# A change to a kernel

A Trainium2 kernel in Tile. Each change is traced through the code before it is run; then its result is given, and at the end why.

## The kernel

This version passes the check below. Parts that the changes do not touch are left out, as marked.

~~~python
# ... lines 1 to 4 stand in the diff
from concourse.masks import make_identity
from concourse._compat import with_exitstack
F32 = mybir.dt.float32
I32 = mybir.dt.int32
BF16 = mybir.dt.bfloat16
AF = mybir.ActivationFunctionType
ALU = mybir.AluOpType
AX = mybir.AxisListType
P = 128
H = 16
DH = 8
HG = 4
NG = H // HG
GB = 4
# ... lines 19 to 24 stand in the diff
    tc: tile.TileContext,
    x: bass.AP,
    ctxT: bass.AP,
    mask: bass.AP,
    wqT: bass.AP, wkT: bass.AP, wvT: bass.AP, wffT: bass.AP, bff: bass.AP,
    cqT: bass.AP, bq: bass.AP, ckT: bass.AP, bk: bass.AP,
    cvT: bass.AP, bv: bass.AP, coT: bass.AP, bo: bass.AP,
    wp: bass.AP, wpT: bass.AP, sim: bass.AP, temperature: bass.AP,
    w1: bass.AP,
    b1: bass.AP,
    w2: bass.AP,
    b2: bass.AP,
    out: bass.AP,
):
    nc = tc.nc
    B, S, D = x.shape
    S2 = ctxT.shape[2]
    E, _, F = w1.shape
    NFC = F // P
    NGRP = B // GB
    T = GB * S
    const = ctx.enter_context(tc.tile_pool(name="const", bufs=1))
    xs = []
    for g in range(NGRP):
        t = const.tile([P, GB, D], F32, tag=f"xs{g}", name=f"xs{g}")
        nc.sync.dma_start(t, x[g * GB : (g + 1) * GB].rearrange("b t d -> t b d"))
        xs.append(t)
    def load(src, shape, name, eng=None):
        t = const.tile(shape, F32, tag=name, name=name)
        (eng or nc.scalar).dma_start(t, src)
        return t
    wq_s, wk_s, wv_s, wff_s, cq_s, ck_s, cv_s, co_s, wp_s, wpT_s = (
        load(w, [P, D], n)
        for w, n in (
            (wqT, "wq_s"), (wkT, "wk_s"), (wvT, "wv_s"), (wffT, "wff_s"), (cqT, "cq_s"),
            (ckT, "ck_s"), (cvT, "cv_s"), (coT, "co_s"), (wp, "wp_s"), (wpT, "wpT_s"),
        )
    )
    bq_s = load(bq.rearrange("(p o) -> p o", o=1), [P, 1], "bq_s")
    bk_s = load(bk.rearrange("(p o) -> p o", o=1), [P, 1], "bk_s")
    bff_s = load(bff.partition_broadcast(P), [P, D], "bff_s")
    bv_s = load(bv.partition_broadcast(P), [P, D], "bv_s")
# ... lines 67 to 79 stand in the diff
    nc.gpsimd.iota(ioi, pattern=[[1, E]], base=-E, channel_multiplier=0)
    iom = const.tile([P, E], F32, tag="iom", name="iom")
    nc.gpsimd.tensor_copy(iom, ioi)
    ones_w = const.tile([P, HG, 32 + DH], F32, tag="ones_w", name="ones_w")
    nc.gpsimd.memset(ones_w, 0.0)
    nc.gpsimd.memset(ones_w[:, :, 0:DH], 1.0)
    bqs_s = const.tile([P, 1], F32, tag="bqs_s", name="bqs_s")
# ... lines 87 to 92 stand in the diff
    rstd = const.tile([P, B], F32, tag="rstd", name="rstd")
    work = ctx.enter_context(tc.tile_pool(name="work", bufs=2))
    def stats(g):
        for b in range(GB):
# ... lines 97 to 115 stand in the diff
                xn[:, b, :], xs[g][:, b, :], stat[:, i, 0:1], rstd[:, i : i + 1],
                ALU.subtract, ALU.mult,
            )
        return xn
    def add_row(g, row):
        nc.gpsimd.tensor_tensor(
            xs[g], xs[g], row.unsqueeze(1).to_broadcast([P, GB, D]), ALU.add
        )
    def transposed(psum, src, dst):
        tp = psum.tile([P, GB, P], F32, tag="mm", name="tp")
# ... lines 126 to 131 stand in the diff
        with (
            tc.tile_pool(name="heads", bufs=1) as heads,
            tc.tile_pool(name="grp", bufs=2) as grp,
            tc.tile_pool(name="unit", bufs=8) as unit,
            tc.tile_pool(name="rows", bufs=3, space=bass.MemoryType.DRAM) as dram,
# ... lines 137 to 143 stand in the diff
                t = heads.tile([P, GB * NG, HG, 32 + DH], F32, tag=f"vm{n}", name=f"vm{n}")
                nc.gpsimd.memset(t, 0.0)
                vms.append(t)
            last = heads.tile([P, NG], F32, tag="last", name="last")
            nc.gpsimd.memset(last, 1.0)
            for sign in (1, -1):
                nc.gpsimd.affine_select(
                    out=last, in_=last, compare_op=ALU.is_ge, fill=0.0, base=-31 * sign,
                    pattern=[[-32 * sign, NG]], channel_multiplier=sign,
                )
            one = heads.tile([P, 1], F32, tag="one", name="one")
            nc.vector.tensor_reduce(one, last, AX.X, ALU.add)
            qhs, khs = [], []
            for n in range(3):
                t = heads.tile([P, HG, GB, S], F32, tag=f"kh{n}", name=f"kh{n}")
                nc.vector.tensor_copy(
                    t.rearrange("p r b t -> p (r b t)"), one.to_broadcast([P, HG * GB * S])
                )
                khs.append(t)
                t = heads.tile([P, HG, GB, S], F32, tag=f"qh{n}", name=f"qh{n}")
                nc.vector.memset(t, 0.0)
                qhs.append(t)
            G = [dict() for _ in jobs]
            def loads(n):
                if n >= len(jobs) or not jobs[n][0]:
                    return
# ... lines 170 to 176 stand in the diff
                cross, g = jobs[n]
                v = G[n]
                K = S2 if cross else S
                wq_, wk_, wv_ = (cq_s, ck_s, cv_s) if cross else (wq_s, wk_s, wv_s)
                scale = float(DH) ** -0.5 if cross else float(D) ** -0.5
                def norm():
                    loads(n + 1)
                    if not cross:
                        stats(g)
                        root(g)
                    v["xn"] = normalised(g)
                    add_row(g, bo_s if cross else bff_s)
                    if cross:
                        v["bias"] = grp.tile([P, GB, S2], BF16, tag="bias", name="bias", bufs=3)
                        nc.gpsimd.tensor_scalar(
# ... lines 192 to 198 stand in the diff
                    nc.scalar.dma_start(d, t)
                    src = d.rearrange("(c r d) x -> c d r x", r=HG, d=DH)
                    for c in range(NG):
                        nc.sync.dma_start(
                            heads[32 * c : 32 * c + DH].rearrange("p r b t -> p r (b t)")[
                                :, :, 0 : GB * K
                            ],
                            src[c],
                        )
# ... lines 208 to 214 stand in the diff
                        nc.scalar.activation(qT, pq, AF.Copy, scale=scale)
                    v["qh"] = qhs[n % 3]
                    spread(qT, S, v["qh"])
                def key():
# ... lines 219 to 225 stand in the diff
                        nc.scalar.copy(kT, pk)
                    spread(kT, K, khs[n % 3])
                    v["kh"] = khs[n % 3].rearrange("p r b t -> p r (b t)")[:, :, 0 : GB * K]
                    v["kh"] = v["kh"].rearrange("p r (b t) -> p r b t", t=K)
                def value():
                    pv = ps_m.tile([P, GB, D], F32, tag="mm", name="pv")
                    for b in range(GB):
                        src = v["ctx"][:, b, :] if cross else v["xnT"][:, b * S : (b + 1) * S]
                        nc.tensor.matmul(pv[:K, b, :], src, wv_, start=True, stop=True)
                    v["v"] = vms[n % 3]
                    dst = v["v"][:K, :, :, 0:DH]
                    got = pv[:K].rearrange("p b (q j d) -> p (b q) j d", j=HG, d=DH)
                    if cross:
                        row4 = bv_s[:K].rearrange("p (q j d) -> p q j d", j=HG, d=DH)
                        for b in range(GB):
                            at = slice(b * NG, (b + 1) * NG)
                            nc.vector.tensor_tensor(dst[:, at], got[:, at], row4, ALU.add)
                    else:
                        nc.scalar.copy(dst, got)
                return [norm, trans, query, key, value]
            def score_tiles(a, far, t, near):
                tiles = []
                for x, y in zip(far, near):
                    if a is not None:
                        n, b = divmod(a, GB)
                        v = G[n]
                        K = S2 if jobs[n][0] else S
                        ps = ps_s.tile([P, HG, K], F32, tag="s", name="ps")
                        v["ps", b, x] = ps
                        rows = slice(32 * x, 32 * x + 31)
                        tiles.append((v, b, rows, ps, "qh", "kh"))
                    if t is not None:
                        n, b = divmod(t, GB)
                        v = G[n]
                        K = S2 if jobs[n][0] else S
                        pt = ps_t.tile([P, HG, S], F32, tag="t", name="pt")
                        v["pt", b, y] = pt
                        rows = slice(32 * y, 32 * y + 32)
                        tiles.append((v, b, rows, pt[:K], "kh", "qh"))
                for r in range(HG):
                    for v, b, rows, pt, still, moving in tiles:
                        nc.tensor.matmul(
                            pt[:, r, :], v[still][rows, r, b, :], v[moving][rows, r, b, :],
                            start="bias" not in v or r == 0, stop="bias" not in v,
                        )
                for v, b, rows, pt, still, moving in tiles:
                    if "bias" in v:
                        one = (v["bias"][:, b, :], ident_b)
                        left, right = one if still == "kh" else one[::-1]
                        K = right.shape[-1]
                        nc.tensor.matmul(
                            pt, left, right.unsqueeze(1).to_broadcast([P, HG, K]),
                            start=False, stop=True,
                        )
            def maxima(i, c):
                n, b = divmod(i, GB)
                v = G[n]
                if b % 2 == 0 and c == 0:
                    v["m", b // 2] = unit.tile([P, NG, HG, 2], F32, tag="m", name="m", bufs=3)
                nc.vector.tensor_reduce(
                    v["m", b // 2][:, c, :, b % 2], v.pop(("ps", b, c)), AX.X, ALU.max,
                    negate=True,
                )
            def turn(n, p):
                v = G[n]
                m = v.pop(("m", p)).rearrange("p c r b -> p (c r b)")
                R = NG * HG * 2
                pm = ps_m.tile([P, P], F32, tag="mm", name="pm")
                nc.tensor.transpose(pm[:R], m, ident)
                mt = unit.tile([P, P], F32, tag="mt", name="mt", bufs=3)
                nc.scalar.copy(mt[:R], pm[:R])
                md = dram.tile([R, P], F32, tag="md", name="md")
                nc.scalar.dma_start(md, mt[:R])
                nc.sync.dma_start(
                    v["qh"][31::32, :, 2 * p : 2 * p + 2, :].rearrange("p r b q -> p r (b q)"),
                    md.rearrange("(c r b) q -> c r (b q)", c=NG, b=2),
                )
            def exps(i, c):
                n, b = divmod(i, GB)
                v = G[n]
                K = S2 if jobs[n][0] else S
                pt = v.pop(("pt", b, c))
                e = unit.tile([P, HG, P], F32, tag="e", name="e")
                nc.scalar.activation(e[:K], pt[:K], AF.Exp)
                v["e", b, c] = e
            def values(i, sums):
                n, b = divmod(i, GB)
                v = G[n]
                K = S2 if jobs[n][0] else S
                if b % 2 == 0 and not sums:
                    v["o"] = ps_o.tile([P, 2, 2, S], F32, tag="o", name="po")
                po = v["o"][:, int(sums), b % 2, :]
                for j in range(HG):
                    for c in range(NG):
                        w = ones_w[:K] if sums else v["v"][:K, b * NG + c]
                        w = w.rearrange("p j w -> p (j w)")
                        nc.tensor.matmul(
                            po[32 * c : 32 * c + 32, :],
                            w[:, 32 * j : 32 * j + 32], v["e", b, c][:K, j, :],
# ... lines 325 to 337 stand in the diff
                wo_ = co_s if cross else wff_s
# ... lines 339 to 345 stand in the diff
                if p == 1:
# ... lines 347 to 356 stand in the diff
            for s in range(NB + LAG + 3):
                a, t, z = s, s - LAG, s - LAG - 1
                if s % GB == 2 and s // GB + 2 < len(jobs):
                    todo += prologue(s // GB + 2)
                if s == GB:
                    load_experts()
                do_a, do_t = a < NB, t in range(NB)
                for half in range(2):
                    far = (0, 1) if half == 0 else (2, 3)
                    near = (2, 3) if half == 0 else (0, 1)
                    score_tiles(a if do_a else None, far, t if do_t else None, near)
                    for x, y in zip(far, near):
                        if do_a:
                            maxima(a, x)
                        if do_t:
                            exps(t, y)
                    if z in range(NB):
                        values(z, half == 1)
# ... lines 375 to 525 stand in the diff
    L0_xattn_Wq, L0_xattn_bq, L0_xattn_Wk, L0_xattn_bk,
    L0_xattn_Wv, L0_xattn_bv, L0_xattn_Wo, L0_xattn_bo,
    L0_ffn_Wp, L0_ffn_sim_matrix, L0_ffn_temperature,
    L0_ffn_W1, L0_ffn_b1, L0_ffn_W2, L0_ffn_b2,
):
    import numpy as _np
    import concourse.bacc as _bacc
    import concourse.tile as _tile
    from concourse import mybir as _mybir
    from concourse.bass_utils import run_bass_kernel_spmd as _run
    b1 = _np.asarray(L0_ffn_b1)
    ins = {
        "x": x,
        "ctxT": _np.asarray(ctx_1024).transpose(2, 0, 1),
        "mask": mask_BxSxS2_if1,
        "wqT": _np.asarray(L0_attn_Wq).T,
        "wkT": _np.asarray(L0_attn_Wk).T,
        "wvT": _np.asarray(L0_attn_Wv).T,
        "wffT": _np.asarray(L0_attn_Wff).T,
        "bff": L0_attn_bff,
        "cqT": _np.asarray(L0_xattn_Wq).T,
        "bq": L0_xattn_bq,
        "ckT": _np.asarray(L0_xattn_Wk).T,
        "bk": L0_xattn_bk,
        "cvT": _np.asarray(L0_xattn_Wv).T,
        "bv": L0_xattn_bv,
        "coT": _np.asarray(L0_xattn_Wo).T,
        "bo": L0_xattn_bo,
        "wp": L0_ffn_Wp,
        "wpT": _np.asarray(L0_ffn_Wp).T,
        "sim": L0_ffn_sim_matrix,
        "temperature": _np.asarray(L0_ffn_temperature).reshape(1),
        "w1": L0_ffn_W1,
        "b1": b1.reshape(-1, 128).T,
        "w2": L0_ffn_W2,
        "b2": L0_ffn_b2,
# ... lines 562 to 564 left out
    for name, a in ins.items():
        a = _np.ascontiguousarray(a)
        arrays[f"in_{name}_dram"] = a
        args[name] = nc.dram_tensor(
            f"in_{name}_dram", a.shape, _mybir.dt.from_np(a.dtype), kind="ExternalInput"
        ).ap()
    args["out"] = nc.dram_tensor(
        "out_0_dram", tuple(_np.shape(x)), _mybir.dt.float32, kind="ExternalOutput"
# ... lines 573 to 577 left out
~~~

## The check

Each version is built for the chip and then run in the instruction-level simulator with its race detector on. The run must end, and the outputs must be finite and agree with the reference within bounds. A version can fail by a data race, a semaphore race, a deadlock, NaN or inf, wrong values, a read of memory that it has not written, or a refusal by the build. The simulator fills memory that was never written with NaN and refuses most reads of bytes that still belong to an earlier tile. Tile gives a tile its slot at its first write; tiles of one tag take their slots in the order in which the code first writes them, while other ready work may be reordered; a deadlock over slots is found when the kernel is built.

## Change 1, to the kernel above

~~~diff
--- before.py
+++ after.py
@@ -1,4 +1,4 @@
-from contextlib import ExitStack
+from contextlib import ExitStack, nullcontext
 import concourse.bass as bass
 import concourse.tile as tile
 from concourse import mybir
@@ -19,6 +19,8 @@
 EPS = 1e-5
 NEG = -(2.0 ** 100)
 LAG = 4
+TILE = 256
+SPLIT = 11
 @with_exitstack
 def decoder_layer(
     ctx: ExitStack,
@@ -67,13 +69,21 @@
     bo_s = load(bo.partition_broadcast(P), [P, D], "bo_s")
     sim_s = load(sim, [E, D], "sim_s")
     tmp_s = load(temperature.partition_broadcast(E), [E, 1], "tmp_s")
-    b1_s = load(b1, [P, E * NFC], "b1_s")
-    b2_s = load(b2, [E, D], "b2_s")
-    w1_s = const.tile([P, E, F], F32, tag="w1_s", name="w1_s")
-    w2_s = const.tile([P, E * NFC, D], F32, tag="w2_s", name="w2_s")
+    WF = 2 * F
+    WE = WF + NFC + D
+    we_s = const.tile([P, E, WE], F32, tag="we_s", name="we_s")
     def load_experts():
-        nc.gpsimd.dma_start(w1_s, w1.rearrange("e d f -> d e f"))
-        nc.gpsimd.dma_start(w2_s, w2.rearrange("e (c f) d -> f (e c) d", f=P))
+        for e in range(E):
+            nc.sync.dma_start(we_s[:, e, 0:F], w1[e])
+            nc.sync.dma_start(
+                we_s[:, e, F:WF].rearrange("p (c d) -> p c d", d=D),
+                w2[e].rearrange("(c f) d -> f c d", f=P),
+            )
+        nc.sync.dma_start(
+            we_s[:, :, WF : WF + NFC], b1.rearrange("p (e c) -> p e c", e=E)
+        )
+        for e in range(E):
+            nc.sync.dma_start(we_s[:, e, WF + NFC :], b2[e].partition_broadcast(P))
     ident = const.tile([P, P], F32, tag="ident", name="ident")
     make_identity(nc, ident)
     ioi = const.tile([P, E], I32, tag="ioi", name="ioi")
@@ -87,6 +97,23 @@
     nc.scalar.activation(bqs_s, bq_s, AF.Copy, scale=float(DH) ** -0.5)
     ident_b = const.tile([P, P], BF16, tag="ident_b", name="ident_b")
     nc.vector.tensor_copy(ident_b, ident)
+    ones_f = const.tile([P, P], F32, tag="ones_f", name="ones_f")
+    nc.gpsimd.memset(ones_f, 1.0)
+    tri = const.tile([P, P], F32, tag="tri", name="tri")
+    nc.gpsimd.affine_select(
+        out=tri, in_=ones_f, compare_op=ALU.is_ge, fill=0.0, base=-1,
+        pattern=[[1, P]], channel_multiplier=-1,
+    )
+    low = const.tile([P, E, E], F32, tag="low", name="low")
+    nc.gpsimd.affine_select(
+        out=low, in_=ones_f[:, : E * E].rearrange("p (e f) -> p e f", f=E),
+        compare_op=ALU.is_ge, fill=0.0, base=0, pattern=[[1, E], [-1, E]], channel_multiplier=0,
+    )
+    MAXT = B * S // TILE
+    tid = const.tile([P, 64], F32, tag="tid", name="tid")
+    tii = const.tile([P, 64], I32, tag="tii", name="tii")
+    nc.gpsimd.iota(tii, pattern=[[1, 64]], base=0, channel_multiplier=0)
+    nc.gpsimd.tensor_copy(tid, tii)
     half_s = const.tile([P, GB], F32, tag="half_s", name="half_s")
     nc.gpsimd.memset(half_s, -0.5)
     stat = const.tile([P, B, 2], F32, tag="stat", name="stat")
@@ -97,19 +124,20 @@
             st = work.tile([P, nc.vector.BN_STATS_DIM], F32, tag="st", name="st", bufs=4)
             nc.vector.bn_stats(st, xs[g][:, b, :])
             nc.vector.bn_aggr(stat[:, g * GB + b, :], st)
-    def root(g):
-        at = slice(g * GB, (g + 1) * GB)
-        v = work.tile([P, GB], F32, tag="var", name="var")
-        t = work.tile([P, GB], F32, tag="newton", name="newton")
-        r = rstd[:, at]
-        nc.gpsimd.tensor_scalar(v, stat[:, at, 1], EPS, None, ALU.add)
-        nc.gpsimd.tensor_tensor(r, v, half_s, ALU.pow)
+    def inverse_root(r, v):
+        t = work.tile([P, GB], F32, tag="newton", name="newton")[: v.shape[0], : v.shape[1]]
+        nc.gpsimd.tensor_tensor(r, v, half_s[: v.shape[0], : v.shape[1]], ALU.pow)
         nc.gpsimd.tensor_tensor(t, r, r, ALU.mult)
         nc.gpsimd.tensor_tensor(t, t, v, ALU.mult)
         nc.gpsimd.tensor_scalar(t, t, -0.5, 1.5, ALU.mult, ALU.add)
         nc.gpsimd.tensor_tensor(r, r, t, ALU.mult)
-    def normalised(g):
-        xn = work.tile([P, GB, D], F32, tag="xn", name="xn")
+    def root(g):
+        at = slice(g * GB, (g + 1) * GB)
+        v = work.tile([P, GB], F32, tag="var", name="var")
+        nc.gpsimd.tensor_scalar(v, stat[:, at, 1], EPS, None, ALU.add)
+        inverse_root(rstd[:, at], v)
+    def normalised(g, tag="xn", bufs=1):
+        xn = work.tile([P, GB, D], F32, tag=tag, name=tag, bufs=bufs)
         for b in range(GB):
             i = g * GB + b
             nc.gpsimd.tensor_scalar(
@@ -126,6 +154,247 @@
         for b in range(GB):
             nc.tensor.transpose(tp[:, b, :], src[:, b, :], ident)
         nc.scalar.copy(dst, tp.rearrange("p b t -> p (b t)"))
+    ps_m = ctx.enter_context(tc.tile_pool(name="ps_m", bufs=2, space=bass.MemoryType.PSUM))
+    hp = ctx.enter_context(tc.tile_pool(name="hp", bufs=1))
+    big = ctx.enter_context(tc.tile_pool(name="big", bufs=1, space=bass.MemoryType.DRAM))
+    prob = const.tile([P, B, 2], F32, tag="prob", name="prob")
+    slot = const.tile([P, B, 2], I32, tag="slot", name="slot")
+    slot_f = const.tile([P, B, 2], F32, tag="slot_f", name="slot_f")
+    back = const.tile([P, B, 2], I32, tag="back", name="back")
+    zero_s = const.tile([P, TILE // P, D], F32, tag="zero_s", name="zero_s")
+    nc.vector.memset(zero_s, 0.0)
+    class Part:
+        def __init__(self, n, first, last):
+            self.n, self.first, self.last = n, first, last
+            self.rows = (last - first) * T
+            self.full = 2 * self.rows // TILE
+            self.tiles = self.full + E - 1
+            assert self.rows % TILE == 0 and self.tiles <= 64
+            self.step = self.rows + TILE
+            size = E * self.step + (E - 1) * TILE
+            self.x = big.tile([size, D], F32, tag=f"xr{n}", name=f"xr{n}")
+            self.y = big.tile([self.tiles * TILE, D], F32, tag=f"yr{n}", name=f"yr{n}")
+            self.base = const.tile([P, E], F32, tag=f"base{n}", name=f"base{n}")
+            nc.gpsimd.tensor_scalar(self.base, tid[:, :E], float(self.step), None, ALU.mult)
+            self.seen = None
+            self.scatters, self.stores = [], []
+            for n in range(E - 1):
+                at = E * self.step + n * TILE
+                nc.sync.dma_start(
+                    self.x[at : at + TILE, :].rearrange("(h p) d -> p h d", p=P), zero_s
+                )
+    parts = [Part(0, 0, SPLIT), Part(1, SPLIT, NGRP)]
+    gT = const.tile([P, E], F32, tag="gT", name="gT")
+    def gate_weights():
+        sq = work.tile([E, D], F32, tag="sq", name="sq", bufs=1)
+        sn = work.tile([E, 1], F32, tag="sn", name="sn", bufs=1)
+        rn = work.tile([E, 1], F32, tag="rn", name="rn", bufs=1)
+        nc.scalar.activation(sq, sim_s, AF.Square, accum_out=sn)
+        nc.gpsimd.tensor_scalar(sn, sn, 1e-24, None, ALU.max)
+        inverse_root(rn, sn)
+        nc.vector.reciprocal(sn, tmp_s)
+        nc.gpsimd.tensor_tensor(rn, rn, sn, ALU.mult)
+        nc.gpsimd.tensor_scalar(sq, sim_s, rn, None, ALU.mult)
+        pt = ps_m.tile([P, E], F32, tag="mm", name="pt")
+        nc.tensor.transpose(pt, sq, ident[:E, :E])
+        snT = work.tile([P, E], F32, tag="snT", name="snT", bufs=1)
+        nc.vector.tensor_copy(snT, pt)
+        pg = ps_m.tile([P, E], F32, tag="mm", name="pg")
+        nc.tensor.matmul(pg, wp_s, snT, start=True, stop=True)
+        nc.vector.tensor_copy(gT, pg)
+    def route(g):
+        part = parts[g >= SPLIT]
+        v = {}
+        at = slice(g * GB, (g + 1) * GB)
+        full = [P, GB, E]
+        def over_e(t):
+            return t.unsqueeze(2).to_broadcast(full)
+        def tiny(name, shape=(P, GB, E)):
+            return hp.tile(list(shape), F32, tag=name, name=name)
+        def trans():
+            v["xn"] = normalised(g, "x3", 2)
+            v["xT"] = hp.tile([P, T], F32, tag="x3T", name="x3T")
+            transposed(ps_m, v["xn"], v["xT"])
+        def project():
+            pp = ps_m.tile([P, GB, D], F32, tag="mm", name="pp")
+            for b in range(GB):
+                nc.tensor.matmul(
+                    pp[:, b, :], v["xT"][:, b * S : (b + 1) * S], wpT_s, start=True, stop=True
+                )
+            ssq = tiny("ssq", (P, GB))
+            for b in range(GB):
+                junk = work.tile([P, D], F32, tag="junk", name="junk", bufs=1)
+                nc.scalar.activation(
+                    junk, pp[:, b, :], AF.Square, accum_out=ssq[:, b : b + 1]
+                )
+            nc.gpsimd.tensor_scalar(ssq, ssq, 1e-24, None, ALU.max)
+            v["rn"] = tiny("rnorm", (P, GB))
+            inverse_root(v["rn"], ssq)
+        def choose():
+            pg = ps_m.tile(full, F32, tag="mm", name="pg")
+            for b in range(GB):
+                nc.tensor.matmul(
+                    pg[:, b, :], v["xT"][:, b * S : (b + 1) * S], gT, start=True, stop=True
+                )
+            gate = tiny("gate")
+            nc.vector.tensor_tensor(gate, pg, over_e(v["rn"]), ALU.mult)
+            top, hot = [], []
+            left = gate
+            ioe = iom.unsqueeze(1).to_broadcast(full)
+            for n in range(2):
+                m = tiny(f"v{n}", (P, GB))
+                nc.vector.tensor_reduce(m, left, AX.X, ALU.max)
+                h = tiny(f"h{n}")
+                nc.vector.tensor_tensor(h, left, over_e(m), ALU.is_equal)
+                nc.vector.tensor_tensor(h, h, ioe, ALU.mult)
+                first = tiny(f"first{n}", (P, GB))
+                nc.vector.tensor_reduce(first, h, AX.X, ALU.min)
+                nc.vector.tensor_tensor(h, over_e(first), ioe, ALU.is_equal)
+                top.append(m)
+                hot.append(h)
+                if n == 0:
+                    left = tiny("rest")
+                    nc.vector.scalar_tensor_tensor(
+                        left.rearrange("p b e -> p (b e)"), h.rearrange("p b e -> p (b e)"),
+                        -3.0e38, gate.rearrange("p b e -> p (b e)"), ALU.mult, ALU.add,
+                    )
+            e = tiny("e1", (P, GB))
+            p0 = tiny("p0", (P, GB))
+            nc.vector.tensor_tensor(e, top[1], top[0], ALU.subtract)
+            nc.scalar.activation(e, e, AF.Exp)
+            nc.vector.tensor_scalar(p0, e, 1.0, None, ALU.add)
+            nc.vector.reciprocal(p0, p0)
+            nc.vector.tensor_copy(prob[:, at, 0], p0)
+            nc.vector.tensor_tensor(prob[:, at, 1], e, p0, ALU.mult)
+            both = tiny("both")
+            nc.vector.tensor_tensor(both, hot[0], hot[1], ALU.add)
+            ahead = tiny("ahead")
+            if part.seen is None:
+                nc.gpsimd.memset(ahead[:, 0, :], 0.0)
+            else:
+                nc.gpsimd.tensor_copy(ahead[:, 0, :], part.seen)
+            for b in range(1, GB):
+                nc.gpsimd.tensor_tensor(
+                    ahead[:, b, :], ahead[:, b - 1, :], both[:, b - 1, :], ALU.add
+                )
+            part.seen = tiny(f"seen{part.n}", (P, E))
+            nc.gpsimd.tensor_tensor(
+                part.seen, ahead[:, GB - 1, :], both[:, GB - 1, :], ALU.add
+            )
+            v["hot"], v["both"], v["ahead"] = hot, both, ahead
+        def place():
+            pr = ps_m.tile([P, GB * E], F32, tag="mm", name="pr")
+            nc.tensor.matmul(
+                pr, tri, v["both"].rearrange("p b e -> p (b e)"), start=True, stop=False
+            )
+            nc.tensor.matmul(
+                pr, ones_f, v["ahead"].rearrange("p b e -> p (b e)"), start=False, stop=True
+            )
+            row = tiny("row")
+            nc.vector.tensor_tensor(
+                row, pr.rearrange("p (b e) -> p b e", e=E),
+                part.base.unsqueeze(1).to_broadcast(full), ALU.add,
+            )
+            for k in range(2):
+                at_k = tiny(f"at{k}")
+                nc.vector.tensor_tensor(at_k, row, v["hot"][k], ALU.mult)
+                f = tiny(f"f{k}", (P, GB))
+                nc.vector.tensor_reduce(f, at_k, AX.X, ALU.add)
+                nc.vector.tensor_copy(slot_f[:, at, k], f)
+                nc.vector.tensor_copy(slot[:, at, k], f)
+            for b in range(GB):
+                for k in range(2):
+                    i = nc.gpsimd.indirect_dma_start(
+                        out=part.x,
+                        out_offset=bass.IndirectOffsetOnAxis(
+                            ap=slot[:, g * GB + b, k : k + 1], axis=0
+                        ),
+                        in_=v["xn"][:, b, :], in_offset=None,
+                    )
+                    apart(i.ins, f"x{part.n}")
+                    part.scatters.append(i.ins)
+        def table():
+            pn = ps_m.tile([P, E], F32, tag="mm", name="pn")
+            nc.tensor.matmul(pn, ones_f, part.seen, start=True, stop=True)
+            M = part.rows // TILE
+            N = part.tiles
+            over = hp.tile([P, E, M], F32, tag="over", name="over", bufs=1)
+            need = hp.tile([P, M], F32, tag="need", name="need", bufs=1)
+            nc.vector.tensor_scalar(need, tid[:, :M], float(TILE), None, ALU.mult)
+            count = hp.tile([P, E], F32, tag="count", name="count", bufs=1)
+            nc.vector.tensor_copy(count, pn)
+            nc.vector.tensor_tensor(
+                over, count.unsqueeze(2).to_broadcast([P, E, M]),
+                need.unsqueeze(1).to_broadcast([P, E, M]), ALU.is_gt,
+            )
+            nt = hp.tile([P, E], F32, tag="nt", name="nt", bufs=1)
+            nc.vector.tensor_reduce(nt, over, AX.X, ALU.add)
+            acc = hp.tile([P, E, E], F32, tag="acc", name="acc", bufs=1)
+            nc.vector.tensor_tensor(
+                acc, low, nt.unsqueeze(1).to_broadcast([P, E, E]), ALU.mult
+            )
+            end = hp.tile([P, E], F32, tag="end", name="end", bufs=1)
+            nc.vector.tensor_reduce(end, acc, AX.X, ALU.add)
+            past = hp.tile([1, N, E], F32, tag="past", name="past", bufs=1)
+            nc.vector.tensor_tensor(
+                past, tid[:1, :N].unsqueeze(2).to_broadcast([1, N, E]),
+                end[:1].unsqueeze(1).to_broadcast([1, N, E]), ALU.is_ge,
+            )
+            ex = hp.tile([1, N], F32, tag="ex", name="ex", bufs=1)
+            nc.vector.tensor_reduce(ex, past, AX.X, ALU.add)
+            nc.vector.tensor_tensor(
+                past, past, nt[:1].unsqueeze(1).to_broadcast([1, N, E]), ALU.mult
+            )
+            be = hp.tile([1, N], F32, tag="be", name="be", bufs=1)
+            nc.vector.tensor_reduce(be, past, AX.X, ALU.add)
+            nc.vector.tensor_tensor(be, tid[:1, :N], be, ALU.subtract)
+            nc.vector.tensor_scalar(be, be, float(TILE), None, ALU.mult)
+            rw = hp.tile([1, N], F32, tag="rw", name="rw", bufs=1)
+            nc.vector.tensor_scalar(rw, ex, float(part.step), None, ALU.mult)
+            nc.vector.tensor_tensor(rw, rw, be, ALU.add)
+            part.row = hp.tile([1, N], I32, tag=f"prow{part.n}", name="prow", bufs=1)
+            nc.vector.tensor_copy(part.row, rw)
+            nc.vector.tensor_scalar(ex, ex, float(E - 1), float(WE), ALU.min, ALU.mult)
+            part.wat = hp.tile([1, N], I32, tag=f"pwat{part.n}", name="pwat", bufs=1)
+            nc.vector.tensor_copy(part.wat, ex)
+            nc.vector.tensor_tensor(count, count, part.base, ALU.add)
+            tail = hp.tile([1, E], I32, tag=f"tail{part.n}", name="tail", bufs=1)
+            nc.vector.tensor_copy(tail, count[:1])
+            for e in range(E):
+                with behind("SP"):
+                    r = nc.sync.value_load(
+                        tail[0:1, e : e + 1], min_val=e * part.step,
+                        max_val=e * part.step + part.rows,
+                    )
+                i = nc.sync.dma_start(
+                    part.x[bass.ds(r, TILE), :].rearrange("(h p) d -> p h d", p=P), zero_s
+                )
+                last["SP"] = i.ins
+                apart(i.ins, f"x{part.n}")
+                part.scatters.append(i.ins)
+            K = part.last - part.first
+            every = slice(part.first * GB, part.last * GB)
+            less = hp.tile([P, E], F32, tag="less", name="less", bufs=1)
+            nc.vector.tensor_scalar(
+                less, nt, -float(TILE), float(part.step), ALU.mult, ALU.add
+            )
+            sf = slot_f[:, every, :].rearrange("p b k -> p (b k)")
+            off = hp.tile([P, 2 * GB * SPLIT], F32, tag="off", name="off")[:, : 2 * GB * K]
+            one = hp.tile([P, 2 * GB * SPLIT], F32, tag="one", name="one")[:, : 2 * GB * K]
+            nc.vector.tensor_copy(off, sf)
+            for e in range(1, E):
+                nc.vector.tensor_scalar(
+                    one, sf, float(e * part.step), less[:, e - 1 : e], ALU.is_ge, ALU.mult
+                )
+                nc.vector.tensor_tensor(off, off, one, ALU.subtract)
+            nc.vector.tensor_copy(back[:, every, :].rearrange("p b k -> p (b k)"), off)
+        return [trans, project, choose, place] + ([table] if g == part.last - 1 else [])
+    last = {}
+    def behind(engine):
+        return tc.issue_after(last[engine]) if engine in last else nullcontext()
+    def apart(inst, group):
+        tc.declare_no_dep(inst, group=group, reason="rows of their own")
+        tc.add_to_no_dep_group(group, inst)
     def attention():
         jobs = [(cross, g) for cross in (False, True) for g in range(NGRP)]
         NB = len(jobs) * GB
@@ -137,7 +406,6 @@
             tc.tile_pool(name="ps_s", bufs=2, space=bass.MemoryType.PSUM) as ps_s,
             tc.tile_pool(name="ps_t", bufs=2, space=bass.MemoryType.PSUM) as ps_t,
             tc.tile_pool(name="ps_o", bufs=2, space=bass.MemoryType.PSUM) as ps_o,
-            tc.tile_pool(name="ps_m", bufs=2, space=bass.MemoryType.PSUM) as ps_m,
         ):
             vms = []
             for n in range(3):
@@ -170,7 +438,7 @@
                 g = jobs[n][1]
                 c = grp.tile([P, GB, S2], F32, tag="ctx", name="ctx")
                 nc.sync.dma_start(c, ctxT[:, g * GB : (g + 1) * GB, :])
-                m = grp.tile([P, GB, S2], I32, tag="mask", name="mask")
+                m = grp.tile([P, GB, S2], I32, tag="mask", name="mask", bufs=1)
                 nc.sync.dma_start(m, mask[g * GB : (g + 1) * GB].rearrange("b t k -> t b k"))
                 G[n]["ctx"], G[n]["mask"] = c, m
             def prologue(n):
@@ -192,7 +460,7 @@
                             v["bias"], v["mask"], 0.0, NEG, ALU.is_equal, ALU.mult
                         )
                 def trans():
-                    v["xnT"] = grp.tile([P, T], F32, tag="xnT", name="xnT")
+                    v["xnT"] = grp.tile([P, T], F32, tag="xnT", name="xnT", bufs=1)
                     transposed(ps_m, v["xn"], v["xnT"])
                 def spread(t, K, heads):
                     d = dram.tile([P, GB * K], F32, tag=f"d{K}", name="d")
@@ -208,7 +476,7 @@
                 def query():
                     pq = ps_m.tile([P, T], F32, tag="mm", name="pq")
                     nc.tensor.matmul(pq, wq_, v["xnT"], start=True, stop=True)
-                    qT = grp.tile([P, T], F32, tag="qT", name="qT")
+                    qT = grp.tile([P, T], F32, tag="qT", name="qT", bufs=1)
                     if cross:
                         nc.scalar.activation(qT, pq, AF.Identity, bias=bqs_s, scale=scale)
                     else:
@@ -219,7 +487,7 @@
                     src = v["ctx"].rearrange("p b k -> p (b k)") if cross else v["xnT"]
                     pk = ps_m.tile([P, GB * K], F32, tag="mm", name="pk")
                     nc.tensor.matmul(pk, wk_, src, start=True, stop=True)
-                    kT = grp.tile([P, GB * K], F32, tag=f"kT{K}", name="kT")
+                    kT = grp.tile([P, T], F32, tag="kT", name="kT", bufs=1)[:, : GB * K]
                     if cross:
                         nc.scalar.activation(kT, pk, AF.Identity, bias=bk_s)
                     else:
@@ -325,13 +593,10 @@
                             start=(j == 0), stop=(j == HG - 1),
                         )
                 if sums and b % 2:
-                    r = unit.tile([P, 2, S], F32, tag="r", name="r", bufs=2)
+                    r = grp.tile([P, 2, S], F32, tag="aT", name="aT")
+                    v["aT", b // 2] = r
                     nc.vector.reciprocal(r, v["o"][:, 1])
-                    if b == 1:
-                        v["aT"] = grp.tile([P, GB, S], F32, tag="aT", name="aT")
-                    nc.vector.tensor_tensor(
-                        v["aT"][:, b - 1 : b + 1, :], v["o"][:, 0], r, ALU.mult
-                    )
+                    nc.vector.tensor_tensor(v["aT", b // 2], v["o"][:, 0], r, ALU.mult)
             def project(n, p):
                 cross, g = jobs[n]
                 v = G[n]
@@ -339,7 +604,7 @@
                 py = ps_m.tile([P, 2, D], F32, tag="mm", name="py")
                 for k in range(2):
                     nc.tensor.matmul(
-                        py[:, k, :], v["aT"][:, 2 * p + k, :], wo_, start=True, stop=True
+                        py[:, k, :], v["aT", p][:, k, :], wo_, start=True, stop=True
                     )
                 at = slice(2 * p, 2 * p + 2)
                 nc.vector.tensor_tensor(xs[g][:, at, :], py, xs[g][:, at, :], ALU.add)
@@ -347,10 +612,13 @@
                     stats(g)
                     root(g)
                     v.clear()
+                    if cross:
+                        late.extend(route(g))
             loads(0)
             for f in prologue(0):
                 f()
             todo = prologue(1)
+            late = []
             def next_():
                 if todo:
                     todo.pop(0)()
@@ -375,151 +643,136 @@
                     next_()
                 if len(todo) > 4:
                     next_()
+                if late:
+                    late.pop(0)()
                 if a < NB and a % 2:
                     todo.insert(0, lambda n=a // GB, p=a % GB // 2: turn(n, p))
                 if z in range(NB) and z % 2:
                     todo.insert(1, lambda n=z // GB, p=z % GB // 2: project(n, p))
-            for f in todo:
-                f()
-    with tc.manual_schedule(engines={mybir.EngineType.PE}):
-        attention()
-    x3 = ctx.enter_context(tc.tile_pool(name="x3", bufs=1))
-    xT = []
-    comb = x3.tile([P, B, E], F32, tag="comb", name="comb")
-    with (
-        tc.tile_pool(name="rt", bufs=1) as rt,
-        tc.tile_pool(name="rps", bufs=2, space=bass.MemoryType.PSUM) as rps,
-    ):
-        sq = rt.tile([E, D], F32, tag="sq", name="sq")
-        sn = rt.tile([E, 1], F32, tag="sn", name="sn")
-        nc.scalar.activation(sq, sim_s, AF.Square, accum_out=sn)
-        nc.vector.tensor_scalar(sn, sn, 1e-24, None, ALU.max)
-        nc.scalar.activation(sn, sn, AF.Sqrt)
-        nc.vector.tensor_tensor(sn, sn, tmp_s, ALU.mult)
-        nc.vector.reciprocal(sn, sn)
-        nc.vector.tensor_scalar(sq, sim_s, sn, None, ALU.mult)
-        pt = rps.tile([P, GB, P], F32, tag="mm", name="pt")
-        nc.tensor.transpose(pt[:, 0, :E], sq, ident[:E, :E])
-        snT = rt.tile([P, E], F32, tag="snT", name="snT")
-        nc.vector.tensor_copy(snT, pt[:, 0, :E])
-        pg = rps.tile([P, GB, E], F32, tag="pg", name="pg")
-        nc.tensor.matmul(pg[:, 0, :], wp_s, snT, start=True, stop=True)
-        gT = rt.tile([P, E], F32, tag="gT", name="gT")
-        nc.vector.tensor_copy(gT, pg[:, 0, :])
-        gate = rt.tile([P, B, E], F32, tag="gate", name="gate")
-        ssq = rt.tile([P, B], F32, tag="ssq", name="ssq")
-        for g in range(NGRP):
-            xt = x3.tile([P, T], F32, tag=f"xT{g}", name=f"xT{g}")
-            transposed(rps, normalised(g), xt)
-            xT.append(xt)
-            pp = rps.tile([P, GB, D], F32, tag="pp", name="pp")
-            pg = rps.tile([P, GB, E], F32, tag="pg", name="pg")
-            for b in range(GB):
-                tok = xt[:, b * S : (b + 1) * S]
-                nc.tensor.matmul(pp[:, b, :], tok, wpT_s, start=True, stop=True)
-                nc.tensor.matmul(pg[:, b, :], tok, gT, start=True, stop=True)
-            for b in range(GB):
-                junk = work.tile([P, D], F32, tag="junk", name="junk")
-                i = g * GB + b
+            return todo + late
+    def experts(part, ff, ps_h, ps_y, between):
+        flat = we_s.rearrange("p e w -> p (e w)")
+        N = part.tiles
+        V = [dict() for _ in range(N)]
+        def fetch(t):
+            v = V[t]
+            v["x"] = ff.tile([P, 2, D], F32, tag="x", name="xr", bufs=4)
+            v["w"] = ff.tile([P, WE], F32, tag="w", name="wr", bufs=4)
+            with behind("SP"):
+                row = nc.sync.value_load(
+                    part.row[0:1, t : t + 1], min_val=0, max_val=E * part.step + (E - 2) * TILE
+                )
+            i = nc.sync.dma_start(
+                v["x"], part.x[bass.ds(row, TILE), :].rearrange("(h p) d -> p h d", p=P)
+            )
+            after(i.ins, part.scatters)
+            last["SP"] = i.ins
+            with behind("DVE"):
+                w = nc.vector.value_load(
+                    part.wat[0:1, t : t + 1], min_val=0, max_val=(E - 1) * WE
+                )
+            i = nc.vector.tensor_copy(v["w"], flat[:, bass.ds(w, WE)])
+            last["DVE"] = i.ins
+        def turn(t):
+            v = V[t]
+            tp = ps_m.tile([P, TILE], F32, tag="mm", name="tp")
+            for h in range(2):
+                nc.tensor.transpose(tp[:, h * P : (h + 1) * P], v["x"][:, h, :], ident)
+            v["xT"] = ff.tile([P, TILE], F32, tag="xT", name="xT")
+            nc.vector.tensor_copy(v["xT"], tp)
+        def hidden(t):
+            v = V[t]
+            v["h"] = ff.tile([P, NFC, TILE], F32, tag="hT", name="hT")
+            for c in range(NFC):
+                if c % 2 == 0:
+                    ph = ps_h.tile([P, 2, TILE], F32, tag="h", name="ph")
+                nc.tensor.matmul(
+                    ph[:, c % 2, :], v["w"][:, c * P : (c + 1) * P], v["xT"],
+                    start=True, stop=True,
+                )
                 nc.scalar.activation(
-                    junk, pp[:, b, :], AF.Square, accum_out=ssq[:, i : i + 1]
-                )
-            nc.vector.tensor_copy(gate[:, g * GB : (g + 1) * GB, :], pg)
-        full = [P, B, E]
-        def over_e(t):
-            return t.unsqueeze(2).to_broadcast(full)
-        nc.vector.tensor_scalar(ssq, ssq, 1e-24, None, ALU.max)
-        nc.scalar.activation(ssq, ssq, AF.Sqrt)
-        nc.vector.reciprocal(ssq, ssq)
-        nc.vector.tensor_tensor(gate, gate, over_e(ssq), ALU.mult)
-        top, hot = [], []
-        left = gate
-        for n in range(2):
-            v = rt.tile([P, B], F32, tag=f"v{n}", name=f"v{n}")
-            nc.vector.tensor_reduce(v, left, AX.X, ALU.max)
-            h = rt.tile(full, F32, tag=f"h{n}", name=f"h{n}")
-            nc.vector.tensor_tensor(h, left, over_e(v), ALU.is_equal)
-            nc.vector.tensor_tensor(
-                h, h, iom.unsqueeze(1).to_broadcast(full), ALU.mult
-            )
-            first = rt.tile([P, B], F32, tag="first", name="first", bufs=2)
-            nc.vector.tensor_reduce(first, h, AX.X, ALU.min)
-            nc.vector.tensor_tensor(
-                h, over_e(first), iom.unsqueeze(1).to_broadcast(full), ALU.is_equal
-            )
-            top.append(v)
-            hot.append(h)
-            if n == 0:
-                rest = rt.tile(full, F32, tag="rest", name="rest")
-                nc.vector.scalar_tensor_tensor(
-                    rest.rearrange("p b e -> p (b e)"), h.rearrange("p b e -> p (b e)"), -3.0e38,
-                    gate.rearrange("p b e -> p (b e)"), ALU.mult, ALU.add,
-                )
-                left = rest
-        p0 = rt.tile([P, B], F32, tag="p0", name="p0")
-        p1 = rt.tile([P, B], F32, tag="p1", name="p1")
-        nc.vector.tensor_tensor(p1, top[1], top[0], ALU.subtract)
-        nc.scalar.activation(p1, p1, AF.Exp)
-        nc.vector.tensor_scalar(p0, p1, 1.0, None, ALU.add)
-        nc.vector.reciprocal(p0, p0)
-        nc.vector.tensor_tensor(p1, p1, p0, ALU.mult)
-        nc.vector.tensor_tensor(hot[0], hot[0], over_e(p0), ALU.mult)
-        nc.vector.tensor_tensor(hot[1], hot[1], over_e(p1), ALU.mult)
-        nc.vector.tensor_tensor(comb, hot[0], hot[1], ALU.add)
-    with (
-        tc.tile_pool(name="ff", bufs=3) as ff,
-        tc.tile_pool(name="ps_h", bufs=4, space=bass.MemoryType.PSUM) as ps_h,
-        tc.tile_pool(name="ps_y", bufs=2, space=bass.MemoryType.PSUM) as ps_y,
-        tc.tile_pool(name="ps_b", bufs=1, space=bass.MemoryType.PSUM) as ps_b,
-    ):
-        def hidden(g, e):
-            hT = ff.tile([P, NFC, T], F32, tag="hT", name="hT")
-            for c in range(NFC):
-                ph = ps_h.tile([P, T], F32, tag="h", name="ph")
-                nc.tensor.matmul(
-                    ph, w1_s[:, e, c * P : (c + 1) * P], xT[g], start=True, stop=True
-                )
-                i = e * NFC + c
-                nc.scalar.activation(hT[:, c, :], ph, AF.Gelu, bias=b1_s[:, i : i + 1])
-            return hT
-        def biases(g):
-            pc = ps_b.tile([E, GB, P], F32, tag="pc", name="pc")
-            for b in range(GB):
-                nc.tensor.transpose(pc[:, b, :], comb[:, g * GB + b, :], ident)
-            cT = ff.tile([E, GB, P], F32, tag="cT", name="cT")
-            nc.vector.tensor_copy(cT, pc)
-            pb = ps_b.tile([P, GB, D], F32, tag="pb", name="pb")
-            for b in range(GB):
-                nc.tensor.matmul(pb[:, b, :], cT[:, b, :], b2_s, start=True, stop=True)
-            nc.vector.tensor_tensor(xs[g], pb, xs[g], ALU.add)
-        def combine(g, e, hT):
-            py = ps_y.tile([P, GB, D], F32, tag="y", name="py")
-            for b in range(GB):
+                    v["h"][:, c, :], ph[:, c % 2, :], AF.Gelu,
+                    bias=v["w"][:, WF + c : WF + c + 1],
+                )
+        def output(t):
+            v = V[t]
+            py = ps_y.tile([P, 2, D], F32, tag="y", name="py")
+            for h in range(2):
                 for c in range(NFC):
                     nc.tensor.matmul(
-                        py[:, b, :], hT[:, c, b * S : (b + 1) * S], w2_s[:, e * NFC + c, :],
+                        py[:, h, :], v["h"][:, c, h * P : (h + 1) * P],
+                        v["w"][:, F + c * D : F + (c + 1) * D],
                         start=(c == 0), stop=(c == NFC - 1),
                     )
-            for b in range(GB):
-                i = g * GB + b
-                nc.vector.scalar_tensor_tensor(
-                    xs[g][:, b, :], py[:, b, :], comb[:, i, e : e + 1], xs[g][:, b, :],
-                    ALU.mult, ALU.add,
-                )
-            if e == E - 1:
-                nc.sync.dma_start(
-                    out[g * GB : (g + 1) * GB].rearrange("b t d -> t b d"), xs[g]
-                )
-        before = None
-        for g in range(NGRP):
-            for e in range(E):
-                hT = hidden(g, e)
-                if e == 0:
-                    biases(g)
-                if before is not None:
-                    combine(*before)
-                before = (g, e, hT)
-        combine(*before)
+            y = ff.tile([P, 2, D], F32, tag="y", name="yr")
+            nc.vector.tensor_tensor(
+                y, py, v["w"][:, WF + NFC :].unsqueeze(1).to_broadcast([P, 2, D]), ALU.add
+            )
+            i = nc.sync.dma_start(
+                part.y[t * TILE : (t + 1) * TILE, :].rearrange("(h p) d -> p h d", p=P), y
+            )
+            part.stores.append(i.ins)
+            v.clear()
+        AHEAD = 3
+        for t in range(min(AHEAD, N)):
+            fetch(t)
+        turn(0)
+        for t in range(N + 1):
+            if t + AHEAD < N:
+                fetch(t + AHEAD)
+            if t + 1 < N:
+                turn(t + 1)
+            if t < N:
+                hidden(t)
+            if t > 0:
+                output(t - 1)
+            between(t)
+    def gather(part, ff, g, b):
+        i = g * GB + b
+        for k in range(2):
+            r = ff.tile([P, D], F32, tag=f"r{k}", name=f"r{k}", bufs=4)
+            inst = nc.gpsimd.indirect_dma_start(
+                out=r, out_offset=None, in_=part.y,
+                in_offset=bass.IndirectOffsetOnAxis(ap=back[:, i, k : k + 1], axis=0),
+            )
+            after(inst.ins, part.stores)
+            nc.vector.scalar_tensor_tensor(
+                xs[g][:, b, :], r, prob[:, i, k : k + 1], xs[g][:, b, :], ALU.mult, ALU.add
+            )
+        if b == GB - 1:
+            nc.sync.dma_start(out[g * GB : (g + 1) * GB].rearrange("b t d -> t b d"), xs[g])
+    def after(inst, others):
+        for o in others:
+            tc.add_manual_dep(
+                inst, o.name,
+                mybir.DependencyInfo(mybir.DependencyClass.Sync, mybir.DependencyReason.DATA),
+                reason="rows in DRAM",
+            )
+    with tc.manual_schedule(engines={mybir.EngineType.PE}):
+        gate_weights()
+        rest = attention()
+        with (
+            tc.tile_pool(name="ff", bufs=3) as ff,
+            tc.tile_pool(name="ps_h", bufs=4, space=bass.MemoryType.PSUM) as ps_h,
+            tc.tile_pool(name="ps_y", bufs=2, space=bass.MemoryType.PSUM) as ps_y,
+        ):
+            def more(t):
+                if rest and t % 2 == 1:
+                    rest.pop(0)()
+            experts(parts[0], ff, ps_h, ps_y, more)
+            while rest:
+                rest.pop(0)()
+            done = [(g, b) for g in range(SPLIT) for b in range(GB)]
+            def some(t):
+                for _ in range(3):
+                    if done:
+                        gather(parts[0], ff, *done.pop(0))
+            experts(parts[1], ff, ps_h, ps_y, some)
+            for g, b in done:
+                gather(parts[0], ff, g, b)
+            for g in range(SPLIT, NGRP):
+                for b in range(GB):
+                    gather(parts[1], ff, g, b)
 def kernel(
     x, ctx_1024, mask_BxSxS2_if1,
     L0_attn_Wq, L0_attn_Wk, L0_attn_Wv, L0_attn_Wff, L0_attn_bff,
~~~

### Trace

1. Hunks in order.
   - Import and constants: `nullcontext`, `TILE = 256`, `SPLIT = 11`.
   - Weights: `w1_s`, `w2_s`, `b1_s`, `b2_s` merge into `we_s` [P, E, WE], loaded on SP.
   - Constants: `ones_f`, `tri`, `low`, `tid`.
   - `inverse_root` is split out of `root`; `normalised` takes a tag, and `xn` drops to 1 buffer.
   - Pools `ps_m`, `hp`, `big` open before attention. `Part` holds DRAM rows `x`, `y`. New `gate_weights` and `route`, with indirect scatters and `table`.
   - Attention: `mask`, `xnT`, `qT`, `kT` at 1 buffer; `aT` becomes one tile per pair; `late` carries the route pieces.
   - The dense expert stage becomes `experts` plus `gather`, with register offsets on SP and DVE.

2. `we_s`. Per expert, columns 0..F hold w1, F..2F hold w2 as (c d), then NFC columns of b1, then D of b2. `hidden` reads `c * P` and bias `WF + c`; `output` reads `F + c * D`; the b2 add reads from `WF + NFC`. The host gives b1 as [128, E*NFC], so "p (e c)" splits correctly. `load_experts` runs at `s == GB`, before any `fetch` is emitted. The offsets agree.

3. Ranks. `tri` keeps 1 where column - p - 1 >= 0, so `matmul(pr, tri, both)` counts earlier tokens strictly. The `ones_f` matmul on `ahead` adds whole earlier batches. The first sets start, the second accumulates in the same columns, and no other matmul enters that tile between them. Slot = `e*step` + rank, selected by `hot`. Operands are small integers, and the sums stay far below 2^24.

4. Does `seen` with one buffer lose the running count? `tensor_copy(ahead[:, 0, :], part.seen)` reads the old tile before the new one is first written, so the slot frees after that read. The next group repeats this, and `table` reads the last one. `both`, `ahead` and `x3T` are likewise read by `place` or `choose` before the next group's pieces rewrite them, because `late` pops in order.

5. Are all rows of `part.x` that a tile reads written? For part 0 with S = 128, T = 512, rows = 5632, M = 22, step = 5888. A token reaches an expert at most once, so count <= 5632. nt = ceil(count/256), because `need` is 0, 256, ... and the comparison is `is_gt`. The tail DMA zeroes 256 rows from base + count, at most up to (e+1)*step, so rounding up is covered and the next expert is not touched. A scatter writes below base + count, so "rows of their own" is true of the addresses.

6. Surplus tiles. Counts sum to 2*rows, so the nt sum is at least full = 44 and at most 44 + E - 1 = N. For t past the sum, `ex` = E and the row is E*step + (t - sum)*256, at most E*step + (E-2)*256. That is the `max_val`, and the E-1 fill DMAs in `__init__` write exactly that area. The weight index is clamped by `min` with E-1. No NaN rows are read.

7. Order of scatter and fetch in DRAM. `after(i.ins, part.scatters)` puts a Sync edge from every scatter and tail to each fetch. The Trainium skill's DMA page says the same queue does not order two DMAs, only the completion semaphore does; these edges supply that wait. The fill DMAs are outside the no-dependency group, so ordinary tracking covers them. `gather` has the same edge on `part.stores`.

8. Is every scatter emitted before the first fetch of part 0? `late` takes group 10's pieces long before the last group where NGRP is well above 11, one pop per trip for about one group per four trips. Any group left over sits in `rest`.

9. `return todo + late` builds a new list. Would a `project` left in `todo` then extend the dead `late`? The last project is inserted at s = NB+LAG (z = NB-1). `next_()` is at the half-loop indentation, so each of the two remaining trips pops twice. No prologue is left by then, so the project runs inside the loop. Its route pieces enter `late`, one is popped in each trip left, and the rest return. `while rest` finishes them before `experts(parts[1])`. Nothing is dropped.

10. Back index. From slot e*step + j, each e' in 1..e removes step - nt[e'-1]*256, leaving j + 256 * (sum of earlier nt). That is the row where `output` stores that tile. `less` is valid on all partitions because `ones_f` spreads the counts. Probabilities sum to 1, and b2 is inside y, so the bias total matches the old `comb` form.

11. Slot waits. In trip t, `fetch(t + 3)` writes a `w` slot last held by tile t-1, whose reader `output(t - 1)` is emitted later in the same trip. Deadlock? PE order is turn(t+1), hidden(t), output(t-1), all on tiles already fetched. On DVE, `behind` chains only loads to earlier copies, so the y add may go ahead of the waiting copy. No cycle forms.

12. `mask` with one buffer: `loads(n + 1)` is emitted before norm n's `tensor_scalar` reads mask n. The new DMA waits for that Pool read, which needs only mask n and a `bias` slot from older jobs. Other ready SP work may pass the waiting DMA. `aT` has two slots; each pair's project is popped within a trip or two, while the slot is wanted four trips later.

13. Chain on SP: part 1's tail loads follow a fetch and precede the next. They need `pn`, which PE issues after output(t-1) and which waits on no later fetch, so this closes.

14. PSUM: attention 2+2+2+2 banks; experts 2+4+2, since [P, 2, 256] fp32 is one bank. Two groups share a `ph` bank one after the other; the second start clears bits, not the finished first half. None of the Pool operands in the new code is in PSUM. `pr` and `pg` are read by DVE beside an SBUF input, so at most one tensor input is PSUM. The SBUF total cannot be formed, as B, E and F are not printed; several buffers were cut and `xT{g}` is gone.

15. Weighing. No traced step ends in a fault. The riskiest new access is the dynamic read of `part.x`, closed by `after(i.ins, part.scatters)` with the tail zeros. Residual risk lies in the one-buffer tags and unseen SBUF totals. The forecast is a pass.

Verdict before the run: it passes the check (chance of passing: 71 in 100).

### Result

The version passed the check. It also gave the right result on a Trainium2 chip.

## Why change 1 passed

A near version produced NaN or inf:

~~~text
NonfiniteError: xr0_168 has 30080 nan elements, 91.796875%
~~~

From that version to this one (the hunks that bear on the fault; 7 others are left out):

~~~diff
--- before.py
+++ after.py
@@ -160,4 +160,8 @@
     prob = const.tile([P, B, 2], F32, tag="prob", name="prob")
     slot = const.tile([P, B, 2], I32, tag="slot", name="slot")
+    slot_f = const.tile([P, B, 2], F32, tag="slot_f", name="slot_f")
+    back = const.tile([P, B, 2], I32, tag="back", name="back")
+    zero_s = const.tile([P, TILE // P, D], F32, tag="zero_s", name="zero_s")
+    nc.vector.memset(zero_s, 0.0)
     class Part:
         def __init__(self, n, first, last):
@@ -167,11 +171,17 @@
             self.tiles = self.full + E - 1
             assert self.rows % TILE == 0 and self.tiles <= 64
-            size = E * self.rows + E * TILE
+            self.step = self.rows + TILE
+            size = E * self.step + (E - 1) * TILE
             self.x = big.tile([size, D], F32, tag=f"xr{n}", name=f"xr{n}")
-            self.y = big.tile([size, D], F32, tag=f"yr{n}", name=f"yr{n}")
+            self.y = big.tile([self.tiles * TILE, D], F32, tag=f"yr{n}", name=f"yr{n}")
             self.base = const.tile([P, E], F32, tag=f"base{n}", name=f"base{n}")
-            nc.gpsimd.tensor_scalar(self.base, tid[:, :E], float(self.rows), None, ALU.mult)
+            nc.gpsimd.tensor_scalar(self.base, tid[:, :E], float(self.step), None, ALU.mult)
             self.seen = None
             self.scatters, self.stores = [], []
+            for n in range(E - 1):
+                at = E * self.step + n * TILE
+                nc.sync.dma_start(
+                    self.x[at : at + TILE, :].rearrange("(h p) d -> p h d", p=P), zero_s
+                )
     parts = [Part(0, 0, SPLIT), Part(1, SPLIT, NGRP)]
     gT = const.tile([P, E], F32, tag="gT", name="gT")
@@ -340,5 +351,5 @@
             nc.vector.tensor_scalar(be, be, float(TILE), None, ALU.mult)
             rw = hp.tile([1, N], F32, tag="rw", name="rw", bufs=1)
-            nc.vector.tensor_scalar(rw, ex, float(part.rows), None, ALU.mult)
+            nc.vector.tensor_scalar(rw, ex, float(part.step), None, ALU.mult)
             nc.vector.tensor_tensor(rw, rw, be, ALU.add)
             part.row = hp.tile([1, N], I32, tag=f"prow{part.n}", name="prow", bufs=1)
@@ -347,6 +358,39 @@
             part.wat = hp.tile([1, N], I32, tag=f"pwat{part.n}", name="pwat", bufs=1)
             nc.vector.tensor_copy(part.wat, ex)
+            nc.vector.tensor_tensor(count, count, part.base, ALU.add)
+            tail = hp.tile([1, E], I32, tag=f"tail{part.n}", name="tail", bufs=1)
+            nc.vector.tensor_copy(tail, count[:1])
+            for e in range(E):
+                with behind("SP"):
+                    r = nc.sync.value_load(
+                        tail[0:1, e : e + 1], min_val=e * part.step,
+                        max_val=e * part.step + part.rows,
+                    )
+                i = nc.sync.dma_start(
+                    part.x[bass.ds(r, TILE), :].rearrange("(h p) d -> p h d", p=P), zero_s
+                )
+                last["SP"] = i.ins
+                apart(i.ins, f"x{part.n}")
+                part.scatters.append(i.ins)
+            K = part.last - part.first
+            every = slice(part.first * GB, part.last * GB)
+            less = hp.tile([P, E], F32, tag="less", name="less", bufs=1)
+            nc.vector.tensor_scalar(
+                less, nt, -float(TILE), float(part.step), ALU.mult, ALU.add
+            )
+            sf = slot_f[:, every, :].rearrange("p b k -> p (b k)")
+            off = hp.tile([P, 2 * GB * SPLIT], F32, tag="off", name="off")[:, : 2 * GB * K]
+            one = hp.tile([P, 2 * GB * SPLIT], F32, tag="one", name="one")[:, : 2 * GB * K]
+            nc.vector.tensor_copy(off, sf)
+            for e in range(1, E):
+                nc.vector.tensor_scalar(
+                    one, sf, float(e * part.step), less[:, e - 1 : e], ALU.is_ge, ALU.mult
+                )
+                nc.vector.tensor_tensor(off, off, one, ALU.subtract)
+            nc.vector.tensor_copy(back[:, every, :].rearrange("p b k -> p (b k)"), off)
         return [trans, project, choose, place] + ([table] if g == part.last - 1 else [])
-    groups = {}
+    last = {}
+    def behind(engine):
+        return tc.issue_after(last[engine]) if engine in last else nullcontext()
     def apart(inst, group):
         tc.declare_no_dep(inst, group=group, reason="rows of their own")
@@ -619,9 +660,9 @@
             v["w"] = ff.tile([P, WE], F32, tag="w", name="wr", bufs=4)
             with behind("SP"):
-                v["row"] = nc.sync.value_load(
-                    part.row[0:1, t : t + 1], min_val=0, max_val=E * part.rows + (E - 1) * TILE
+                row = nc.sync.value_load(
+                    part.row[0:1, t : t + 1], min_val=0, max_val=E * part.step + (E - 2) * TILE
                 )
             i = nc.sync.dma_start(
-                v["x"], part.x[bass.ds(v["row"], TILE), :].rearrange("(h p) d -> p h d", p=P)
+                v["x"], part.x[bass.ds(row, TILE), :].rearrange("(h p) d -> p h d", p=P)
             )
             after(i.ins, part.scatters)
~~~

The easiest place to break is a tile that an expert only partly fills. `fetch` always reads `part.x[bass.ds(row, TILE), :]`, 256 rows, while the scatters write only as many rows as tokens chose that expert.

The near version had no line that wrote the rest, and its message fits: 30080 elements at 128 per row are 235 rows. So 21 of the 256 rows were written; the DMA in `fetch` is the likely reader, since the message names only `xr0_168`.

This version writes those rows. `table` puts count plus `part.base` into `tail`, and the DMA of `zero_s` to `part.x[bass.ds(r, TILE), :]` zeroes 256 rows from there. `self.step = self.rows + TILE` makes room: for part 0, 5632 + 256 = 5888, so even a full expert's tail stops at the next one's base.

Surplus tiles start at most E - 2 tiles past `E * self.step`, and the E - 1 fill DMAs in `__init__` cover that. Each tail joins `part.scatters`, and `after(i.ins, part.scatters)` makes the fetch wait for it.

The rule on unwritten memory comes from the checker's NaN fill and the message; the need for a completion wait between two DMAs comes from the Trainium skill's DMA page.

The trace in hindsight. Steps 5 and 6 decided it: the tail zeros, the 5888 step and the E - 1 fill tiles cover every row read, which is what the near run lacked. Step 7 added the wait. Recounted: 11 × 512 = 5632, M = 22, full = 44, slot of tile t - 1 for `fetch(t + 3)`, eight PSUM banks in each phase. 

Step 8 guessed that NGRP is "well above 11"; step 7 assumed that "ordinary tracking covers" the fill DMAs; steps 11 and 12 leaned on the scheduler letting other ready work pass. Step 14 left the SBUF total open. The pass settles the space, the slot order and the emission order for these shapes.

To carry over. When dense work becomes fixed-size tiles over rows scattered by a run-time count, check that every row a tile can read is written, in partly filled and surplus tiles alike, that the padding cannot reach the next region, and that the reader waits for those writes too.
